# A change to a kernel

A Trainium2 kernel in Tile. Each change is traced through the code before it is run; then its result is given, and at the end why.

## The inputs

From the reference program:

~~~python
kernel_name = 'mk_cond_resid_d2_seqx_r2_6e4bb0'
_drawn_inputs = setup_inputs
def setup_inputs(seed: int=0):
    np.random.seed(seed)
    _w = jnp.asarray
    def _rec_inputs():
        import jax
        import jax.numpy as jnp
        _rk = jax.random.key(seed)
        x = -1.528e-05 + 0.9999 * jax.random.normal(jax.random.fold_in(_rk, 1), (128, 128, 512), jnp.float32)
        _lenS = 128 - jax.random.randint(jax.random.fold_in(_rk, 7), (128,), 0, max(1, 128 // 4) + 1, jnp.int32)
        _lenS2 = 128 - jax.random.randint(jax.random.fold_in(_rk, 8), (128,), 0, max(1, 128 // 4) + 1, jnp.int32)
        cond_1024 = -0.00608245 + 1.00131 * jax.random.normal(jax.random.fold_in(_rk, 11), (128, 512), jnp.float32)
        return (x, cond_1024)
    x, cond_1024 = _rec_inputs()
    def _L0_cond_setup():
        import jax, jax.numpy as jnp
        import numpy as np
        LATENT = 512
        key = jax.random.key(seed)
        k1, k2, k3, k4 = jax.random.split(key, 4)
        B, T, D = (64, 256, LATENT)
        h_t = jax.random.normal(k1, (B, D), dtype=jnp.float32)
        z = jax.random.normal(k2, (B, T, D), dtype=jnp.float32)
        bound = 1.0 / np.sqrt(2 * D)
        W = jax.random.uniform(k3, (D, 2 * D), minval=-bound, maxval=bound, dtype=jnp.float32)
        b = jax.random.uniform(k4, (D,), minval=-bound, maxval=bound, dtype=jnp.float32)
        alpha = jnp.full((D,), 0.1, dtype=jnp.float32)
        return {'h_t': h_t, 'z': z, 'W': W, 'b': b, 'alpha': alpha}
    _L0_cond_all = _L0_cond_setup()
    _L0_cond_in = {k: v for k, v in _L0_cond_all.items() if k in ('W', 'b', 'alpha')}
    del _L0_cond_all
    def _L1_cond_setup():
        import jax, jax.numpy as jnp
        import numpy as np
        N, T, D, H = (64, 256, 512, 512)
        key = jax.random.key(seed)
        k1, k2, k3, k4 = jax.random.split(key, 4)
        x = jax.random.normal(k1, (N, T, D), dtype=jnp.float32)
        h0 = jax.random.normal(k2, (N, H), dtype=jnp.float32)
        Wx = jax.random.normal(k3, (D, H), dtype=jnp.float32) / jnp.sqrt(jnp.float32(D))
        Wh = jax.random.normal(k4, (H, H), dtype=jnp.float32) / jnp.sqrt(jnp.float32(H))
        b = jnp.zeros((H,), dtype=jnp.float32)
        return {'x': x, 'h0': h0, 'Wx': Wx, 'Wh': Wh, 'b': b}
    _L1_cond_all = _L1_cond_setup()
    _L1_cond_in = {k: v for k, v in _L1_cond_all.items() if k in ('Wx', 'Wh', 'b')}
    del _L1_cond_all
    return {'x': x, 'cond_1024': cond_1024, 'L0_cond_W': _L0_cond_in['W'], 'L0_cond_b': _L0_cond_in['b'], 'L0_cond_alpha': _L0_cond_in['alpha'], 'L1_cond_Wx': _L1_cond_in['Wx'], 'L1_cond_Wh': _L1_cond_in['Wh'], 'L1_cond_b': _L1_cond_in['b']}
def setup_inputs(seed=0):
    import zlib
    import numpy as np
    out = dict(_drawn_inputs(seed))
    spreads = {'L0_cond_alpha': (0.10000000149011612, 0.6), 'L1_cond_b': (0.0, 0.1)}
    factors = {'L0_cond_b': 26.719}
    for name, (base, spread) in spreads.items():
        noise = np.random.default_rng([zlib.crc32(name.encode()), seed]).standard_normal(out[name].shape)
        drawn = base * np.exp(spread * noise) if base else spread * noise
        out[name] = jnp.asarray(drawn.astype(out[name].dtype))
    for name, factor in factors.items():
        out[name] = (out[name] * factor).astype(out[name].dtype)
    return out
~~~

## The kernel

This version passes the check below.

~~~python
from contextlib import ExitStack
import concourse.bass as bass
import concourse.tile as tile
from concourse import mybir
from concourse._compat import with_exitstack
F32 = mybir.dt.float32
AF = mybir.ActivationFunctionType
ALU = mybir.AluOpType
@with_exitstack
def kernel_body(
    ctx: ExitStack,
    tc: tile.TileContext,
    x: bass.AP,
    cond: bass.AP,
    w0: bass.AP,
    b0: bass.AP,
    alpha: bass.AP,
    wx1: bass.AP,
    wh1: bass.AP,
    b1: bass.AP,
    out: bass.AP,
):
    nc = tc.nc
    N, T, D = x.shape
    P = 128
    C = D // P
    Q = 4
    S = 32
    G = 4
    H = G // 2
    NG = T // G
    LAG = 2 * G
    assert N == P and D == Q * C * S and T % G == 0
    const = ctx.enter_context(tc.tile_pool(name="const", bufs=1))
    xpool = ctx.enter_context(tc.tile_pool(name="xpool", bufs=6))
    opool = ctx.enter_context(tc.tile_pool(name="opool", bufs=3))
    tpool = ctx.enter_context(tc.tile_pool(name="tpool", bufs=5))
    spool = ctx.enter_context(tc.tile_pool(name="spool", bufs=1))
    cpool = ctx.enter_context(tc.tile_pool(name="cpool", bufs=2))
    hpool = ctx.enter_context(tc.tile_pool(name="hpool", bufs=2))
    work = ctx.enter_context(tc.tile_pool(name="work", bufs=2))
    psum = ctx.enter_context(tc.tile_pool(name="psum", bufs=1, space=bass.MemoryType.PSUM))
    plan = []
    def at(time, fn, *args):
        plan.append((time, len(plan), fn, args))
    STATE, PRODUCT = 3.57, 1.73
    def share(t):
        g, k = divmod(t, G)
        return (((), (0, 1), (2, 3), (4, 5, 6)) if g == 0 else ((0, 1), (2, 3), (4, 5), (6,)))[k]
    start, clock = [], 15.0
    for t in range(T + LAG + 4):
        start.append(clock)
        g = t // G
        layers = (t < T) + (t >= LAG)
        groups = (g + 1 < NG) + (1 <= g <= NG)
        busy = STATE * layers + PRODUCT * len(share(t)) * groups + (STATE if t < G - 1 else 0.0)
        clock += max(busy, STATE + (3.0 if t < T else 0.7))
    x_in = {}
    x_view = x.rearrange("(a i) t (q r) -> t q i a r", i=S, q=Q)
    o_view = out.rearrange("(a i) t (q r) -> t q i a r", i=S, q=Q)
    both = (nc.sync, nc.scalar)
    def load_x(t, engines=(nc.sync,)):
        x_in[t] = xpool.tile([P, C, P], F32, tag="x", name=f"x_{t}")
        for q in range(Q):
            engines[q % len(engines)].dma_start(out=x_in[t][q * S : (q + 1) * S], in_=x_view[t, q])
    def store(t, o):
        for q in range(Q):
            engine = both[q % 2] if t == T - 1 else nc.sync
            engine.dma_start(out=o_view[t, q], in_=o[q * S : (q + 1) * S])
    w_in = {}
    def load_w0(h, name):
        view = w0.rearrange("(a i) (h q r) -> h q i a r", i=S, h=2, q=Q)[h]
        tile_ = tpool.tile([P, C, G, P], F32, tag="T", name=f"{name}_in")
        w_in[name] = tile_.rearrange("p a m r -> p (a m) r")
        for q in range(Q):
            both[q % 2].dma_start(out=w_in[name][q * S : (q + 1) * S], in_=view[q])
    def load_w1(w, name):
        view = w.rearrange("(q c j) n -> q j c n", q=Q, c=C)
        tile_ = tpool.tile([P, C, G, P], F32, tag="T", name=f"{name}_in")
        w_in[name] = tile_.rearrange("p c m r -> p c (m r)")
        for q in range(Q):
            nc.sync.dma_start(out=w_in[name][q * S : (q + 1) * S], in_=view[q])
    rows = const.tile([S, 3, S], F32, tag="rows", name="rows")
    turned = const.tile([S, 3, S], F32, tag="turned", name="turned")
    per_feature = const.tile([P, 3, C], F32, tag="per_feature", name="per_feature")
    leak = const.tile([P, C], F32, tag="leak", name="leak")
    cond_in = work.tile([P, C, P], F32, tag="s", name="cond_in")
    condT = const.tile([P, C, P], F32, tag="condT", name="condT")
    def load_small():
        nc.gpsimd.memset(rows, 0.0)
        for i, v in enumerate((b0, alpha, b1)):
            nc.gpsimd.dma_start(
                out=rows[: Q * C, i], in_=v.rearrange("(a j) -> a j", j=S)
            )
        cond_view = cond.rearrange("(a i) (q r) -> q i a r", i=S, q=Q)
        for q in range(Q):
            nc.gpsimd.dma_start(out=cond_in[q * S : (q + 1) * S], in_=cond_view[q])
    def small_vectors():
        nc.vector.transpose(turned, rows)
        for q in range(Q):
            nc.vector.tensor_copy(
                per_feature[q * S : (q + 1) * S], turned[:, :, q * C : (q + 1) * C]
            )
        nc.vector.tensor_scalar(leak, per_feature[:, 1], -1.0, 1.0, ALU.mult, ALU.add)
    def from_natural(dst, src):
        nc.vector.transpose(
            dst.rearrange("p c (a i) -> p c a i", i=S), src.rearrange("p a (c j) -> p c a j", j=S)
        )
    def to_natural(dst, src):
        nc.vector.transpose(
            dst.rearrange("p a (c j) -> p c a j", j=S), src.rearrange("p c (a i) -> p c a i", i=S)
        )
    def transpose_w0(w_T, name, kc):
        nc.vector.transpose(
            w_T[:, kc].rearrange("p m (q i) -> p m q i", i=S),
            w_in[name].rearrange("p (q m) (c j) -> p c m q j", q=Q, j=S)[:, kc],
        )
    def permute_w1(w_P, name, kc):
        nc.scalar.copy(
            w_P[:, kc].rearrange("p m (q j) -> p m q j", q=Q),
            w_in[name][:, kc].rearrange("p (q m j) -> p m q j", q=Q, m=C),
        )
    class Layer:
        def __init__(self, name, bias):
            self.name, self.bias = name, bias
            self.sums, self.kept, self.bank, self.pre, self.state = {}, {}, {}, {}, {}
            self.w = const.tile([P, C, C, P], F32, tag=f"w{name}", name=f"w{name}")
            self.wh = const.tile([P, C, C, P], F32, tag=f"wh{name}", name=f"wh{name}")
            self.right = {1: self.block(0, 0), 2: self.block(1, 0), 3: self.block(1, 1)}
            for i in (4, 5, 6, 7):
                self.right[i] = const.tile([P, 2, 2, P], F32, tag=f"w{name}{i}", name=f"w{name}{i}")
        def block(self, k, n):
            return self.w[:, 2 * k : 2 * k + 2, 2 * n : 2 * n + 2, :]
        def combine_weights(self, i, eng):
            r, b = self.right, self.block
            one, two = {
                5: (b(0, 1), b(0, 0)), 6: (b(1, 1), r[5]), 7: (b(1, 1), b(0, 1)), 4: (b(1, 0), r[6])
            }[i]
            eng.tensor_tensor(r[i], one, two, ALU.subtract)
        def act(self, g, i, k):
            return ring[g][:, 2 * k : 2 * k + 2, H * i : H * i + H, :]
        def add_up(self, g, i):
            n, a, s = self.name, lambda i, k: self.act(g, i, k), self.sums
            s[g, i] = spool.tile([P, 2, H, P], F32, tag=f"s{n}_{i}", name=f"s{n}_{g}_{i}")
            if i == 1:
                nc.gpsimd.tensor_tensor(s[g, i], a(1, 0), a(1, 1), ALU.add)
            else:
                one, two = {
                    2: (s[g, 1], a(0, 0)), 3: (a(0, 0), a(1, 0)), 4: (a(0, 1), s.get((g, 2)))
                }[i]
                nc.gpsimd.tensor_tensor(s[g, i], one, two, ALU.subtract)
        def left(self, g, i):
            if i in (1, 2, 4):
                return self.act(g, *{1: (0, 0), 2: (0, 1), 4: (1, 1)}[i])
            return self.sums[g, {5: 1, 6: 2, 7: 3, 3: 4}[i]]
        def multiply(self, g, i, tag, first):
            if first:
                self.bank[tag] = psum.tile(
                    [P, 2, H * P], F32, tag=f"ps{tag}{self.name}", name=f"ps{tag}{self.name}_{g}_{i}"
                )
            ps, a, w = self.bank[tag], self.left(g, i), self.right[i]
            for m in range(2):
                for c in range(2):
                    nc.tensor.matmul(
                        ps[:, m], w[:, c, m, :], a[:, c],
                        start=first and m == 0 and c == 0, stop=c == 1, skip_group_check=True,
                    )
        def evacuate(self, dst, tag, half):
            for m in range(2):
                f = 2 * half + m
                nc.scalar.activation(
                    dst[:, m].rearrange("p h b -> p (h b)"), self.bank[tag][:, m], AF.Identity,
                    bias=self.bias[:, f : f + 1],
                )
        def keep(self, g, i, tag, half):
            s = spool.tile([P, 2, H, P], F32, tag=f"k{self.name}_{i}", name=f"k{self.name}_{g}_{i}")
            self.evacuate(s, tag, half)
            self.kept[i] = s
        def result(self, g, i, half):
            self.pre[g, i, half] = cpool.tile(
                [P, 2, H, P], F32, tag=f"c{self.name}_{i}{half}", name=f"c{self.name}_{g}_{i}{half}",
                bufs=1 + i,
            )
            return self.pre[g, i, half]
        def add(self, g, i, half, tag, kept):
            flat = lambda s: s.rearrange("p m h b -> p m (h b)")
            nc.vector.tensor_tensor(
                flat(self.result(g, i, half)), self.bank[tag], flat(self.kept[kept]), ALU.add
            )
        def last(self, g):
            self.evacuate(self.result(g, 1, 0), "x", 0)
        def products(self, g, places, time):
            if not 0 <= g < NG:
                return time
            order = (
                (1, "x", True, self.keep, (g, "p1", "x", 0)),
                (5, "v", True, self.keep, (g, "p5", "v", 1)),
                (6, "x", False, self.keep, (g, "u2", "x", 1)),
                (3, "v", False, self.add, (g, 0, 1, "v", "u2")),
                (7, "x", False, self.add, (g, 1, 1, "x", "p5")),
                (2, "v", True, self.add, (g, 0, 0, "v", "p1")),
                (4, "x", False, self.last, (g,)),
            )
            for place in places:
                i, tag, first, fn, args = order[place]
                at(time, self.multiply, g, i, tag, first)
                time += PRODUCT
                at(time + 0.05, fn, *args)
            return time
        def from_inputs(self, t, half):
            g, k = divmod(t, G)
            return self.pre[g, k // H, half][:, :, k % H]
        def state_bank(self, t, half):
            self.state[t, half] = psum.tile(
                [P, 2, P], F32, tag=f"ps{half}{self.name}", name=f"ps{half}{self.name}_{t}"
            )
            return self.state[t, half]
        def seed(self, t, half):
            nc.scalar.copy(self.state_bank(t, half), self.from_inputs(t, half))
        def state_product(self, t, half, h):
            alone = (t, half) not in self.state
            ps = self.state_bank(t, half) if alone else self.state[t, half]
            for m in range(2):
                for c in range(C):
                    nc.tensor.matmul(
                        ps[:, m], self.wh[:, c, 2 * half + m, :], h[t - 1][:, c],
                        start=alone and m == 0 and c == 0, stop=c == C - 1, skip_group_check=True,
                    )
        def input_product(self, t):
            g, k = divmod(t, G)
            ps = [self.state_bank(t, half) for half in range(2)]
            for c in range(C):
                for m in range(C):
                    nc.tensor.matmul(
                        ps[m // 2][:, m % 2], self.w[:, c, m, :], ring[g][:, c, k],
                        start=c == 0 and m % 2 == 0, stop=False, skip_group_check=True,
                    )
    L0, L1 = Layer("a", per_feature[:, 0]), Layer("b", per_feature[:, 2])
    ring = {}
    h0, h1, s0 = {-1: condT}, {-1: condT}, {}
    two = (slice(0, 2), slice(2, 4))
    def prepare_x(t):
        g, k = divmod(t, G)
        if k == 0:
            ring[g] = tpool.tile([P, C, G, P], F32, tag="T", name=f"T_{g}")
        from_natural(ring[g][:, :, k, :], x_in.pop(t))
    def at_of(t):
        g, k = divmod(t, G)
        return ring[g][:, :, k]
    def gate0(t, i):
        if i == 0:
            s0[t] = work.tile([P, C, P], F32, tag="s", name=f"s_{t}")
            h0[t] = hpool.tile([P, C, P], F32, tag="h0", name=f"h0_{t}")
        ps = L0.state.pop((t, i))
        if t < G:
            for m in range(2):
                f = 2 * i + m
                nc.scalar.activation(s0[t][:, f], ps[:, m], AF.Sigmoid, bias=L0.bias[:, f : f + 1])
        else:
            nc.scalar.activation(s0[t][:, two[i]], ps, AF.Sigmoid)
    def mix0(t, i):
        s = s0[t]
        nc.vector.tensor_tensor(s[:, two[i]], s[:, two[i]], at_of(t)[:, two[i]], ALU.mult)
        for m in (2 * i, 2 * i + 1):
            nc.vector.scalar_tensor_tensor(
                s[:, m], h0[t - 1][:, m], leak[:, m : m + 1], s[:, m], ALU.mult, ALU.add
            )
    def tanh0(t, i):
        nc.scalar.activation(h0[t][:, two[i]], s0[t][:, two[i]], AF.Tanh)
    def residual(t, i, h):
        r = at_of(t)[:, two[i]]
        nc.gpsimd.tensor_tensor(r, r, h[t][:, two[i]], ALU.add)
    def tanh1(t, i):
        if i == 0:
            h1[t] = hpool.tile([P, C, P], F32, tag="h1", name=f"h1_{t}")
        ps = L1.state.pop((t, i))
        if t == 0:
            first = work.tile([P, 2, P], F32, tag="first", name=f"first_{i}")
            nc.vector.tensor_tensor(first, ps, L1.from_inputs(t, i), ALU.add)
            ps = first
        nc.scalar.activation(h1[t][:, two[i]], ps, AF.Tanh)
    def finish(t):
        o = opool.tile([P, C, P], F32, tag="o", name=f"o_{t}")
        to_natural(o, at_of(t))
        store(t, o)
    at(0.0, load_small)
    at(0.1, load_w0, 1, "wz")
    at(0.2, load_x, 0, both)
    at(0.3, load_w0, 0, "wh0")
    at(0.4, load_x, 1, (nc.scalar,))
    for n, t in enumerate((4, 5, 6, 7)):
        at(0.5 + 0.01 * n, load_x, t)
    at(7.0, prepare_x, 0)
    at(7.01, load_x, 2)
    for kc in range(C):
        at(7.5 + 0.7 * kc, transpose_w0, L0.w, "wz", kc)
    at(10.0, L0.input_product, 0)
    at(10.1, from_natural, condT, cond_in)
    for kc in range(C):
        at(10.5 + 0.7 * kc, transpose_w0, L0.wh, "wh0", kc)
    at(14.0, small_vectors)
    at(14.1, prepare_x, 1)
    at(14.11, load_x, 3)
    at(14.12, load_w1, wx1, "wx")
    at(14.13, load_w1, wh1, "wh1")
    for n, t in enumerate((4, 5)):
        at(14.2 + 0.1 * n, prepare_x, t)
    for n, t in enumerate((6, 7)):
        at(start[0] + 6.0 + 0.1 * n, prepare_x, t)
    for n, i in enumerate((5, 6, 4, 7)):
        at(start[0] + 6.5 + 0.1 * n, L0.combine_weights, i, nc.vector)
    for n, i in enumerate((1, 2, 4, 3)):
        at(start[0] + 6.7 + 0.1 * n, L0.add_up, 1, i)
    at(start[0] + 6.05, prepare_x, 2)
    at(start[1] + 7.0, prepare_x, 3)
    for kc in range(C):
        at(start[2] + 6.0 + 1.5 * kc, permute_w1, L1.w, "wx", kc)
        at(start[5] + 5.0 + 1.5 * kc, permute_w1, L1.wh, "wh1", kc)
    for n, i in enumerate((5, 6, 7, 4)):
        at(start[3] + 3.0 + 1.3 * n, L1.combine_weights, i, nc.gpsimd)
    for t in range(T + LAG):
        g, k = divmod(t, G)
        now = start[t]
        if t + 3 * G < T + G and t + 2 * G < T:
            at(now + 0.01, load_x, t + 2 * G)
        if t < T:
            for i in range(2):
                end = now + STATE * (1 + i) / 2
                at(now + STATE * i / 2, L0.state_product, t, i, h0)
                at(end + 0.05, gate0, t, i)
                at(end + 0.5, mix0, t, i)
                at(end + 1.75, tanh0, t, i)
                if t + 1 >= G and t + 1 < T:
                    due = start[G] - 1.5 + 0.4 * i if t == G - 1 else end + 2.2
                    at(due, L0.seed, t + 1, i)
                at(end + 2.3, residual, t, i, h0)
            now += STATE
        if t < G - 1:
            at(now + 0.6, L0.input_product, t + 1)
            now += STATE
        u = t - LAG
        if u >= 0:
            for i in range(2):
                end = now + STATE * (1 + i) / 2
                at(now + STATE * i / 2, L1.state_product, u, i, h1)
                at(end + 0.05, tanh1, u, i)
                if u + 1 < T:
                    at(end + 0.5, L1.seed, u + 1, i)
                at(end + 0.6, residual, u, i, h1)
            at(end + 1.4, finish, u)
            now += STATE
        now = L0.products(g + 1, share(t), now)
        now = L1.products(g - 1, share(t), now)
        if t < G:
            at((start[2] + 1.0, start[2] + 6.5, start[3] + 0.5, start[3] + 5.8)[t], prepare_x, t + LAG)
        elif t + LAG < T:
            at(0.45 * start[t] + 0.55 * start[t + 1], prepare_x, t + LAG)
        if k == G - 1:
            a, b, c = start[t + 1], start[t + 2], start[t + 3]
            for i, due0, due1 in (
                (1, a - 0.25 * (a - start[t]), max(a - 0.12 * (a - start[t]), start[t] + STATE + 2.4)),
                (2, a + 0.07 * (b - a), a + 0.2 * (b - a)),
                (4, a + 0.55 * (b - a), a + 0.65 * (b - a)),
                (3, b + 0.45 * (c - b), b + 0.55 * (c - b)),
            ):
                if g + 2 < NG:
                    at(due0, L0.add_up, g + 2, i)
                if g < NG:
                    at(due1, L1.add_up, g, i)
    with tc.manual_schedule():
        for _, _, fn, args in sorted(plan, key=lambda p: p[:2]):
            fn(*args)
_INS = [
    "x", "cond_1024", "L0_cond_W", "L0_cond_b", "L0_cond_alpha",
    "L1_cond_Wx", "L1_cond_Wh", "L1_cond_b",
]
_OUTS = [((128, 128, 512), "float32")]
def kernel(**inputs):
    import numpy as _np
    import concourse.bacc as _bacc
    import concourse.tile as _tile
    from concourse import mybir as _mybir
    from concourse.bass_utils import run_bass_kernel_spmd as _run
    nc = _bacc.Bacc("TRN2", target_bir_lowering=False, num_devices=1)
    arrays, args = {}, []
    for name in _INS:
        a = _np.ascontiguousarray(inputs[name])
        arrays[f"in_{name}_dram"] = a
        args.append(nc.dram_tensor(f"in_{name}_dram", a.shape, _mybir.dt.from_np(a.dtype), kind="ExternalInput").ap())
    for i, (shape, dtype) in enumerate(_OUTS):
        dt = _mybir.dt.from_np(_np.dtype(dtype))
        args.append(nc.dram_tensor(f"out_{i}_dram", shape, dt, kind="ExternalOutput").ap())
    with _tile.TileContext(nc) as tc:
        kernel_body(tc, *args)
    r = _run(nc, [arrays], core_ids=[0])
    got = tuple(r.results[0][f"out_{i}_dram"] for i in range(len(_OUTS)))
    return got[0]
~~~

## The check

Each version is built for the chip and then run in the instruction-level simulator with its race detector on. The run must end, and the outputs must be finite and agree with the reference within bounds. A version can fail by a data race, a semaphore race, a deadlock, NaN or inf, wrong values, a read of memory that it has not written, or a refusal by the build. The simulator fills memory that was never written with NaN and refuses most reads of bytes that still belong to an earlier tile. Tile gives a tile its slot at its first write; tiles of one tag take their slots in the order in which the code first writes them, while other ready work may be reordered; a deadlock over slots is found when the kernel is built. The race detector takes semaphore waits and drains, with what follows from them, as order. Queue order serves between TensorE's matmuls and transposes, except in the row-tile case below; on another engine it does not order a compute instruction's write after an earlier compute instruction's read, whatever the distance. It also counts as data races, when nothing orders them, two engines on one PSUM bank and 32-partition quadrant, reads included; two matmuls from different row tiles of one tiling mode into one bank and quadrant; and two Pool instructions in which different Q7 cores both read or both write the same 16 partitions, the cores being counted from each operand's start partition. A wait on an engine's compute instruction covers its earlier compute instructions. Most reads of SBUF or PSUM bytes last written under another tensor's name are refused, padding included.

## Change 1, to the kernel above

~~~diff
--- before.py
+++ after.py
@@ -46,14 +46,14 @@
     STATE, PRODUCT = 3.57, 1.73
     def share(t):
         g, k = divmod(t, G)
-        return (((), (0, 1), (2, 3), (4, 5, 6)) if g == 0 else ((0, 1), (2, 3), (4, 5), (6,)))[k]
-    start, clock = [], 15.0
+        return (((), (), (), (5, 6)) if g == 0 else ((0, 1), (2, 3), (4, 5), (6,)))[k]
+    start, clock = [], 24.3
     for t in range(T + LAG + 4):
         start.append(clock)
         g = t // G
         layers = (t < T) + (t >= LAG)
         groups = (g + 1 < NG) + (1 <= g <= NG)
-        busy = STATE * layers + PRODUCT * len(share(t)) * groups + (STATE if t < G - 1 else 0.0)
+        busy = STATE * layers + PRODUCT * len(share(t)) * groups + (STATE + 0.6 if t < G - 1 else 0.0)
         clock += max(busy, STATE + (3.0 if t < T else 0.7))
     x_in = {}
     x_view = x.rearrange("(a i) t (q r) -> t q i a r", i=S, q=Q)
@@ -286,38 +286,38 @@
     at(0.0, load_small)
     at(0.1, load_w0, 1, "wz")
     at(0.2, load_x, 0, both)
-    at(0.3, load_w0, 0, "wh0")
-    at(0.4, load_x, 1, (nc.scalar,))
     for n, t in enumerate((4, 5, 6, 7)):
-        at(0.5 + 0.01 * n, load_x, t)
-    at(7.0, prepare_x, 0)
-    at(7.01, load_x, 2)
+        at(0.3 + 0.01 * n, load_x, t, (both[t % 2],))
+    at(0.4, load_w0, 0, "wh0")
+    at(0.5, load_x, 1)
+    at(9.0, small_vectors)
+    at(9.5, prepare_x, 0)
+    at(9.51, load_x, 2)
     for kc in range(C):
-        at(7.5 + 0.7 * kc, transpose_w0, L0.w, "wz", kc)
-    at(10.0, L0.input_product, 0)
-    at(10.1, from_natural, condT, cond_in)
+        at(10.0 + 0.6 * kc, transpose_w0, L0.w, "wz", kc)
+    at(11.9, L0.input_product, 0)
+    for t, time in ((4, 12.6), (5, 13.3), (6, 14.7), (7, 15.4)):
+        at(time, prepare_x, t)
+    for i, time in ((5, 14.0), (6, 16.1), (7, 16.8), (4, 17.5)):
+        at(time, L0.combine_weights, i, nc.vector)
+    for i, time in ((1, 16.2), (2, 17.4), (4, 18.7), (3, 20.0)):
+        at(time, L0.add_up, 1, i)
+    L0.products(1, (0,), 14.4)
+    L0.products(1, (1, 2, 3, 4), 17.4)
+    at(18.2, from_natural, condT, cond_in)
     for kc in range(C):
-        at(10.5 + 0.7 * kc, transpose_w0, L0.wh, "wh0", kc)
-    at(14.0, small_vectors)
-    at(14.1, prepare_x, 1)
-    at(14.11, load_x, 3)
-    at(14.12, load_w1, wx1, "wx")
-    at(14.13, load_w1, wh1, "wh1")
-    for n, t in enumerate((4, 5)):
-        at(14.2 + 0.1 * n, prepare_x, t)
-    for n, t in enumerate((6, 7)):
-        at(start[0] + 6.0 + 0.1 * n, prepare_x, t)
-    for n, i in enumerate((5, 6, 4, 7)):
-        at(start[0] + 6.5 + 0.1 * n, L0.combine_weights, i, nc.vector)
-    for n, i in enumerate((1, 2, 4, 3)):
-        at(start[0] + 6.7 + 0.1 * n, L0.add_up, 1, i)
-    at(start[0] + 6.05, prepare_x, 2)
-    at(start[1] + 7.0, prepare_x, 3)
+        at(18.9 + 0.6 * kc, transpose_w0, L0.wh, "wh0", kc)
+    at(start[0] + 1.0, prepare_x, 1)
+    at(start[0] + 1.01, load_x, 3)
+    at(start[0] + 1.02, load_w1, wx1, "wx")
+    at(start[0] + 1.03, load_w1, wh1, "wh1")
+    at(start[1] + 1.0, prepare_x, 2)
+    at(start[2] + 1.0, prepare_x, 3)
     for kc in range(C):
         at(start[2] + 6.0 + 1.5 * kc, permute_w1, L1.w, "wx", kc)
         at(start[5] + 5.0 + 1.5 * kc, permute_w1, L1.wh, "wh1", kc)
     for n, i in enumerate((5, 6, 7, 4)):
-        at(start[3] + 3.0 + 1.3 * n, L1.combine_weights, i, nc.gpsimd)
+        at(start[3] + 4.5 + 1.3 * n, L1.combine_weights, i, nc.gpsimd)
     for t in range(T + LAG):
         g, k = divmod(t, G)
         now = start[t]
@@ -352,7 +352,7 @@
         now = L0.products(g + 1, share(t), now)
         now = L1.products(g - 1, share(t), now)
         if t < G:
-            at((start[2] + 1.0, start[2] + 6.5, start[3] + 0.5, start[3] + 5.8)[t], prepare_x, t + LAG)
+            at((start[2] + 1.1, start[3] + 0.5, start[3] + 1.2, start[3] + 4.5)[t], prepare_x, t + LAG)
         elif t + LAG < T:
             at(0.45 * start[t] + 0.55 * start[t + 1], prepare_x, t + LAG)
         if k == G - 1:
~~~

### Trace

1. The diff, hunk by hunk.
- `share`, `clock`, `busy`: for g = 0 only places 5 and 6 remain, at t = 3. The clock starts at 24.3, and steps 0 to 2 take 0.6 longer.
- Prologue: reorders `load_x` (tag "x", 6 slots), `load_w0` (tag "T", 5 slots), `small_vectors`, `prepare_x`, `transpose_w0`, `combine_weights`, `add_up` (s tags, 1 slot) and `from_natural` of `condT`. It adds two direct `L0.products(1, ...)` calls (banks psxa, psva) and moves `L1.combine_weights` to start[3]+4.5.
- The times of `prepare_x` for t = 8..11 move.

2. Clock. For t = 0, 1, 2: busy = 3.57 + 0 + 4.17 = 7.74, against a floor of 6.57. For t = 3: 3.57 + 1.73·2 = 7.03. So start = 24.3, 32.04, 39.78, 47.52, 54.55. From t = 4 on the increments use unchanged formulas. The plan is sorted by time and emitted inside `tc.manual_schedule()`, so a fault would be a use emitted before its producer, or a slot needed before its last reader is emitted.

3. Are all seven products of group 1 issued exactly once? The calls give (0,) at 14.4, then (1,2,3,4) at 17.4. In the loop `L0.products(g + 1, share(t), now)` gives () for t = 0, 1, 2 and (5,6) at t = 3. That is 0..6 once each, in order. `L1.products(-1, ...)` returns at its range test. The count agrees.

4. Operands of these products.
- Place 0, i = 1, 14.4: `right[1]` is block(0,0) of `L0.w`, written by transposes at 10.0, 10.6, 11.2, 11.8. The left side is x_4, x_5, prepared at 12.6 and 13.3.
- Place 1, i = 5, 17.4: right 5 at 14.0; the sum i = 1 at 16.2, whose inputs x_6, x_7 are prepared at 14.7 and 15.4.
- Place 2, i = 6, 19.13: right 6 at 16.1 from r[5]; sum 2 at 17.4.
- Place 3, i = 3, 20.86: block(1,1); sum 4 at 18.7, after sum 2.
- Place 4, i = 7, 22.59: right 7 at 16.8; sum 3 at 20.0.
- Places 5 and 6 at start[3]+3.57 and +5.30: i = 2 uses act(0,1) with block(1,0); i = 4 uses act(1,1) with right 4, made at 17.5 after r[6].
Every writer precedes its reader, under the same tile names.

5. The banks: does a multiply reuse a bank before its evacuation? Bank x: place 0, `keep` p1 at 16.18, place 2 at 19.13 accumulating, `keep` u2 at 20.91, place 4 at 22.59, `add` with p5 at 24.37, place 6 at 52.82. Bank v: place 1 ends 19.13, `keep` p5 at 19.18, place 3 at 20.86, `add` with u2 at 22.64. Place 5 then takes a new v tile with `first` true. Reads alternate with writes in emission order, so Tile's dependency tracking orders each pair, bank level included. The accumulating chain keeps its bits: only the first matmul of each chain carries `start`, and the Trainium skill's PSUM page lets a synchronised mid-group read happen. The eight PSUM tags (x, v, 0, 1 for two layers) are unchanged, one bank each.

6. The bias: `keep` on ScalarE reads `per_feature[:, 0]`, at 16.18 first. `small_vectors` now runs at 9.0, after `load_small` at 0.0 wrote `rows` by memset and DMAs. The `leak` read in `mix0` is later still. This move was necessary and was made.

7. Seeds. `seed(4, i)` falls due at start[4]−1.5+0.4i = start[3]+5.53 and +5.93. It reads pre[1,0,0], written by place 5's `add` at start[3]+5.35, and pre[1,0,1], written at 22.64. The margin is 0.18 but emission order holds. pre[1,1,0] comes from `last` at start[4]+0.05; its first reader is the seed of t = 6, issued during t = 5. pre[1,1,1] was written at 24.37.

8. Tag "T". First writes: wz 0.1, wh0 0.4, ring[0] 9.5, ring[1] 12.6, wx 25.32: five slots full. wh1 at 25.33 needs one: wz's last read was the transpose at 11.8. ring[2] at start[2]+1.1: wh0's last transpose was 20.7. ring[3] during t = 4: wx's last permute is start[2]+10.5 = start[3]+2.76, earlier than start[4]. ring[4] during t = 8: wh1's permute ends at start[5]+9.5, before that. ring[5] during t = 12 follows `finish(3)` in t = 11. Each release is emitted before the demand, so no slot cycle appears.

9. Tag "x". x_0, x_4..x_7, x_1 make exactly six. x_2 at 9.51 follows `prepare_x(0)` at 9.5. x_4..x_7 are freed by 15.4. At 24.31 x_8 joins x_1 and x_2; x_3 comes at 25.31 after x_1 goes at 25.3. Then x_9 gives four live, x_2 leaves at start[1]+1.0, x_10 gives four, x_3 and x_8 leave at start[2]+1.0 and +1.1. x_11 is loaded at start[3]+0.01 and prepared at +4.5. Never over six.

10. ring[0] slots: `input_product(t+1)` at start[t]+4.17 reads k = t+1; `prepare_x` 1, 2, 3 are at start[0..2]+1.0. State banks: `gate0(t,1)` is at start[t]+3.62, before `input_product` takes new ps0a and ps1a. `input_product(0)` at 11.9 follows x_0 at 9.5 and all transposes of wz. `condT` at 18.2 and wh at 20.7 precede `state_product(0)` at 24.3.

11. Group 2: `add_up(2,1)` at start[3]+7.03·0.75 = +5.27 reads x_10, x_11, prepared at +1.2 and +4.5. Its single-slot tag was last read by place 1 and sum 2, long before. The `cond_in` slot of tag "s" is free from 18.2, before s_1 needs it.

12. Layer 1: `L1.combine_weights` at start[3]+4.5, 5.8, 7.1, 8.4 follows the last permute of wx at +2.76. The first use, right 5, is at start[4]+8.76. `L1.add_up(0,1)` is due at the larger of start[3]+6.19 and +5.97; `residual(3,1)` is at +5.87, so it sees finished layer-0 outputs. Sum 3 at start[5]+0.55 of that step precedes place 4 at t = 6.

13. Operand legality: PSUM is touched only by ScalarE, VectorE and TensorE; `add_up` and `L1.combine_weights` on gpsimd use SBUF alone, all from partition 0 over 128 partitions. `load_x` for x_4..x_7 issues from sync and scalar, both plain float32 copies. No new tile or size is added.

14. Weighing: no use precedes its producer, each slot is released by an earlier-emitted reader, and the product set stays complete. The riskiest retimed access is `seed(4, 0)` reading pre[1,0,0], closed by the `add` of place 5 emitted 0.18 earlier. The forecast is a pass.

Verdict before the run: it passes the check (chance of passing: 93 in 100).

### Result

The version passed the check. It also gave the right result on a Trainium2 chip.

## Why change 1 passed

A near version read memory that it had not written, or went out of bounds:

~~~text
RuntimeError: Attempt to read data for sbuf tensor wa_88 (id: 12) accessed memory that's uninitialized
~~~

From that version to this one:

~~~diff
--- before.py
+++ after.py
@@ -296,5 +296,5 @@
     for kc in range(C):
         at(10.0 + 0.6 * kc, transpose_w0, L0.w, "wz", kc)
-    at(10.8, L0.input_product, 0)
+    at(11.9, L0.input_product, 0)
     for t, time in ((4, 12.6), (5, 13.3), (6, 14.7), (7, 15.4)):
         at(time, prepare_x, t)
~~~

An easy place to break was the first read of `L0.w`. `input_product` runs over every `c` and `m`, so `self.w[:, c, m, :]` covers the whole tile. `transpose_w0` writes one slice `w_T[:, kc]` per call, at 10.0, 10.6, 11.2 and 11.8. The plan is sorted by time and emitted in that order, so `at(11.9, L0.input_product, 0)` comes after all four, by 0.1. The kernel before the change had 9.6 against 10.0.

The near version differs only in placing that call at 10.8. Slices 0 and 1 had been emitted by then, 2 and 3 had not. Its message names `wa_88`, which fits the tile with tag `w{name}` of layer "a", and says uninitialized memory was read. Likely it was the matmul with `c` = 2, the first to reach an unwritten slice; the message does not name the instruction.

The deciding rule comes from the code and the message: a read emitted before its write has no earlier write to depend on, so Tile's tracking cannot add the missing order. The other moves keep producers ahead too: the place 5 `add` at start[3]+5.35 precedes `seed(4, 0)` at +5.53.

The trace in hindsight. The forecast was right. Step 10 decided it, with `input_product(0)` at 11.9 after "all transposes of wz", the last at 11.8. The last step ranked the seed margin of 0.18 as riskiest; the 0.1 here is smaller and is the one the near run broke.

Step 1 is false in "steps 0 to 2 take 0.6 longer". Step 0 goes from 7.14 to 7.74, but steps 1 and 2 go from 3.57 + 3.46 + 3.57 = 10.60 to 7.74, which is 2.86 shorter. Step 2's totals are right.

Step 6 is false in calling the move of `small_vectors` "necessary": its old time of 14.0 also precedes the first `keep` at 16.18, so the order held without the move.

Step 8 assumes any freed "T" slot can serve the next tile, which no printed line shows; the passing build leaves no slot deadlock there.

To carry over. When a change retimes calls in a plan emitted in time order, compare each consumer's time with the last of the looped writes that fill its operand, since a read emitted before one of those writes finds unwritten memory where nothing has written those bytes before.
